# A change to a kernel

A Trainium2 kernel in raw Bass. Each change is traced through the code before it is run; then its result is given, and at the end why.

## The inputs

The reference program's inputs, by name, type and shape:

~~~text
x: float32 [32, 112, 256]
ctx_768: float32 [32, 375, 192]
L0_xattn_Wq: float32 [256, 1024]
L0_xattn_Wkv: float32 [192, 2048]
L0_xattn_Wproj: float32 [1024, 256]
L0_xattn_bproj: float32 [256]
L0_ffn_gate_w: float32 [256, 8]
L0_ffn_gate_up_w: float32 [8, 256, 1024]
L0_ffn_down_w: float32 [8, 512, 256]
~~~

## The kernel

This version passes the check below. Parts that the changes do not touch are left out, as marked.

~~~python
from contextlib import ExitStack
import numpy as np
import concourse.bass as bass
from concourse import mybir
from concourse.alu_op_type import AluOpType as ALU
F32 = mybir.dt.float32
F32R = mybir.dt.float32r
BF16 = mybir.dt.bfloat16
I32 = mybir.dt.int32
U32 = mybir.dt.uint32
ACT = mybir.ActivationFunctionType
AX = mybir.AxisListType
B, LQ, C = 32, 112, 256
LKV, CTX = 375, 192
H, DK = 16, 64
HD = H * DK
P = 128
NP = B // 2
KT, KR = 3, LKV // 3
LKE = LKV + 1
NJ = HD // P
HB = H // 2
HP = H // 2
HALF = HP // 2
NS = 4
# ... lines 26 to 28 left out
E, FF = 8, 512
TOK = B * LQ
CAP = TOK // P * P
assert CAP == TOK
STRIDE = CAP + P
NT = (2 * TOK + E * (P - 1)) // P
# ... lines 35 to 40 stand in the diff
    if odd:
        second = [("K", 2 * s + 1), ("q", s)] if s < 3 else [("q", s)]
    else:
        second = [("K", 2 * s + 1), ("q", HALF + s)] if s < 3 else [("xT", 0)]
# ... lines 45 to 47 left out
    return [(odd, s, part, kind, a) for part, items in enumerate((first, second, third)) for kind, a in items]
PAIR = [it for odd in (0, 1) for s in range(NS) for it in ahead(odd, s)]
assert len(PAIR) % 2 == 0 and [it[3] for it in PAIR[-2:]] == ["q", "V"]
# ... lines 51 to 53 left out
assert len(START) % 2 == 0
# ... lines 55 to 57 left out
class Ahead:
    def __init__(self, i):
        self.items = START if i is None else LAST if isinstance(i, int) and i == NP - 1 else PAIR
        k = 0 if i is None else i
        base = 0 if i is None else 1
        self.first = i is None
        self.n0 = base * len(START) + k * len(PAIR)
        self.split0 = base * n_split(START) + k * n_split(PAIR)
        self.v0 = base * (len(START) - n_split(START)) + k * (len(PAIR) - n_split(PAIR))
        self.bank0 = base * len(START) % 2
    def at(self, odd, step):
        return [[k for k, it in enumerate(self.items) if it[:3] == (odd, step, part)] for part in range(3)]
    def find(self, odd, kind, a):
        return [k for k, it in enumerate(self.items) if (it[0], it[3], it[4]) == (odd, kind, a)][0]
# ... lines 72 to 79 left out
    def split_in_pair_before(self, odd, kind, a):
        k = [n for n, it in enumerate(PAIR) if (it[0], it[3], it[4]) == (odd, kind, a)][0]
        return self.split0 - n_split(PAIR[k + 1:])
def known(v):
    return isinstance(v, int)
def there(v, end):
    return not known(v) or 0 <= v < end
def over_pairs(eng, body, first=1, end=NP - 1, tail=True):
    for i in range(first):
        body(i)
    with eng.Fori(first, end) as i:
        body(i)
    for i in range(end, NP):
        body(i)
# ... lines 94 to 101 stand in the diff
    return t[b] if known(b) else t[bass.ds(b, 1)].rearrange("o q c -> (o q) c")
def attention_and_experts(nc, x, ctx_in, Wq, Wkv, Wproj, bproj, gate_w, gate_up_w, down_w, out):
    tokens = out[0:TOK, :].rearrange("(b q) c -> b q c", q=LQ)
    bins = nc.dram_tensor("bins", [E * STRIDE + IDLE * P, W], F32).ap()
    with ExitStack() as stack:
        base = (nc.sbuf_base + 63) // 64 * 64
        size = (nc.sbuf_usable_end - base) // 64 * 64 - 64
        stack.enter_context(nc.sbuf_tensor("arena", [P, size // 4], F32))
        place = {"at": base + 64}
        def sb(name, shape, dt):
            bytes_ = int(np.prod(shape[1:])) * (2 if dt == BF16 else 4)
            t = nc.alloc_sbuf_tensor_at(name, shape, dt, offset=place["at"])
            place["at"] += (bytes_ + 31) // 32 * 32
            assert place["at"] <= base + size, name
            return t
        def sem(name):
            return stack.enter_context(nc.semaphore(name))
        ident = sb("ident", [P, P], F32)
        before = sb("before", [LQ, LQ], BF16)
        ones = sb("ones", [LQ, P], BF16)
        iota_e = sb("iota_e", [P, E], F32)
# ... lines 123 to 133 stand in the diff
        wgu_at = place["at"]
        raw = sb("raw", [P, 2, 2 * 2 * FF], F32)
        shared_from = place["at"]
        WqH = sb("WqH", [P, 2, HD], F32R)
        WqL = sb("WqL", [P, 2, HD], F32R)
        WkvH = sb("WkvH", [P, 2 * HD], F32R)
# ... lines 140 to 149 stand in the diff
        q_l = sb("q_l", [P, NJ, 2 * LQ], F32R)
        V = sb("V", [KR, KT, HD], F32)
# ... lines 152 to 158 stand in the diff
        bias = sb("bias", [LQ, C], F32)
        neg_max = sb("neg_max", [LQ, 4], F32)
        row_sum = sb("row_sum", [LQ, 2, HB], F32)
        inv_sum = sb("inv_sum", [LQ, HB], F32)
        inv_wide = sb("inv_wide", [LQ, HB * DK], F32)
        inv_rows = sb("inv_rows", [P, HALF * LQ], F32)
# ... lines 165 to 173 stand in the diff
        x_res = sb("x_res", [LQ, 2, C], F32)
# ... lines 175 to 181 stand in the diff
        minus_half = sb("minus_half", [LQ, 2], F32)
        hnT = sb("hnT", [P, 2, LQ], F32)
        neg_top = sb("neg_top", [LQ, 1], F32)
        gates = sb("gates", [LQ, E], F32)
# ... lines 186 to 189 left out
        chosen = sb("chosen", [LQ, E], BF16)
        bin_at = sb("bin_at", [LQ, E], F32)
        picked = sb("picked", [LQ, 2, E], F32)
        rank2 = sb("rank2", [LQ, 2], F32)
# ... lines 194 to 202 stand in the diff
        h_in = sb("h_in", [P, 4, W], F32)
        hT_h = sb("hT_h", [P, 2, 2, P], F32R)
        hT_l = sb("hT_l", [P, 2, 2, P], F32R)
        silu = sb("silu", [P, FF], F32)
        hid = sb("hid", [P, FF], F32)
        hidT = sb("hidT", [P, FJ, P], F32)
        y_out = sb("y_out", [P, 2, C], F32)
        assert place["at"] <= wd_at
        place["at"] = wd_at
        Wd = sb("Wd", [P, E, FJ, C], F32)
        place["at"] = scratch_at
# ... lines 214 to 218 left out
        t_te = sb("t_te", [P, NT, E], F32)
        t_tc = sb("t_tc", [P, NT, E], F32)
        e_of = sb("e_of", [P, NT], F32)
        prev = sb("prev", [P, NT], F32)
        within = sb("within", [P, NT], F32)
# ... lines 224 to 229 left out
        consts = sem("consts")
# ... lines 231 to 240 left out
        scores_made, max_done, exp_done = sem("scores_made"), sem("max_done"), sem("exp_done")
# ... lines 242 to 255 left out
        counts_made, binat_done, running_done = sem("counts_made"), sem("binat_done"), sem("running_done")
        picked_done, rank_done, row_done = sem("picked_done"), sem("rank_done"), sem("row_done")
        tsum_done, tinv_done = sem("tsum_done"), sem("tinv_done")
        hn_twin = sem("hn_twin")
# ... lines 260 to 279 stand in the diff
        @block.sync
        def _(sp):
            assert shared_from == wgu_at + 4 * 2 * 2 * 2 * FF
            def load_y(b, slot):
                cols = ctx_in[b:b + 1] if known(b) else ctx_in[bass.ds(b, 1)]
                cols = cols.rearrange("o c n -> (o c) n")
                sp.dma_start(y_sb[:, slot, 0, :], cols[0:P]).then_inc(y_in[slot], 16)
                sp.dma_start(y_sb[0:CT, slot, 1, :], cols[P:CTX]).then_inc(y_in[slot], 16)
                sp.dma_start(y_sb[CT:P, slot, 1, :], cols[P:CTX]).then_inc(y_in[slot], 16)
# ... lines 289 to 294 stand in the diff
            load_x(0)
            sp.dma_start(raw[0:CT, 1, :], Wkv[P:CTX, :]).then_inc(raw_in[1], 16)
            sp.dma_start(raw[CT:P, 1, :], Wkv[P:CTX, :]).then_inc(raw_in[1], 16)
            load_y(1, 1)
            sp.dma_start(gw[:], gate_w.rearrange("(k p) e -> p k e", p=P)).then_inc(small_in, 16)
            sp.dma_start(bias[:], bproj.rearrange("(o c) -> o c", o=1).to_broadcast([LQ, C])).then_inc(small_in, 16)
# ... lines 301 to 306 left out
            load_y(2, 0)
            sp.wait_ge(xn_done, 2)
            load_x(1)
            sp.wait_ge(y_lo, 2)
# ... lines 311 to 327 stand in the diff
                        if not known(b) or b >= 2:
                            sp.wait_ge(xb_done, b - 1)
                        sp.dma_start(x_res[:, odd, :], dram_at(x, b)).then_inc(xres_in[odd], 16)
                    if there(b - 1, B):
                        sp.wait_ge(x2_done, b)
                        sp.dma_start(dram_at(tokens, b - 1), x2[:, 1 - odd, :]).then_inc(x2_out[1 - odd], 16)
                    if not known(i) or i + 2 < NP:
# ... lines 335 to 337 left out
                    if odd and (not known(i) or i + 2 < NP):
                        sp.wait_ge(xn_done, 2 * (i + 2))
                        load_x(i + 2)
                    if known(i) and i == NP - 1 and odd:
                        sp.wait_ge(made, a.made(a.find(0, "q", 7)))
                        load_expert(sp, 1)
# ... lines 344 to 355 stand in the diff
            sp.wait_ge(x2_out[0], 16 * NP)
# ... lines 357 to 364 stand in the diff
                                  min_val=0, max_val=E * STRIDE + (IDLE - 1) * P)
                sp.dma_start(h_in[:, slot, :], bins[bass.ds(r, P), :]).then_inc(h_in_ld[slot], 16)
            for t in range(3):
                load_rows(t, t)
            def four_tiles(i):
                for k in range(4):
                    t = 4 * i + k
                    if there(t + 3, NT):
# ... lines 373 to 377 left out
            for k in range(2):
                sp.wait_ge(y_store[k], 16 * ((NT + 1 - k) // 2))
        @block.gpsimd
        def _(pool):
            pool.memset(pad_rows[:], 0.0).then_inc(consts, 1)
            pool.iota(dest[:], [[0, 2]], base=0, channel_multiplier=1,
                      allow_small_or_imprecise_dtypes=True).then_inc(consts, 1)
            pool.memset(ident[:], 0.0).then_inc(consts, 1)
            pool.memset(before[:], 1.0).then_inc(consts, 1)
            pool.memset(ones[:], 1.0).then_inc(consts, 1)
            pool.memset(le_mask[:], 1.0).then_inc(consts, 1)
            pool.memset(minus_half[:], -0.5).then_inc(consts, 1)
            pool.memset(running[:], 0.0).then_inc(consts, 1)
            pool.memset(tile_expert[:], 0).then_inc(consts, 1)
            for t in (yA_h, yA_l, yB):
                pool.memset(t[:, :, LKV:LKE].bitcast(F32), 0.0).then_inc(consts, 1)
            pool.iota(iota_e[:], [[1, E]], base=0, channel_multiplier=0,
                      allow_small_or_imprecise_dtypes=True).then_inc(consts, 1)
            pool.iota(iota_tile[:], [[P, CAP // P]], base=0, channel_multiplier=0,
# ... lines 397 to 408 stand in the diff
            pool.affine_select(out=le_mask[:], in_=le_mask[:], compare_op=ALU.is_ge, fill=0.0, base=0,
                               pattern=[[1, E], [-1, E]], channel_multiplier=0).then_inc(consts, 1)
            def norm_x(pair):
                pool.wait_ge(ag1, 2 * pair + 2)
                pool.sem_inc(passed, 1)
                pool.tensor_scalar(std1[:, :, 0], mv1[:, :, 1], EPS, None, ALU.add).then_inc(eps1, 1)
                pool.wait_ge(eps1, pair + 1)
                pool.tensor_tensor(std1[:, :, 1], std1[:, :, 0], minus_half[:, 0:2], ALU.pow).then_inc(rs1, 1)
                if not known(pair) or pair > 0:
                    a = Ahead(pair - 2 if not known(pair) or pair > 1 else None)
                    pool.wait_ge(made, a.made(a.find(int(a.first), "xT", 1)))
                pool.wait_ge(rs1, pair + 1)
                pool.sem_inc(passed, 1)
                for r in range(2):
                    pool.tensor_scalar(xn[:, r, :], x_sb[:, r, :], mv1[:, r, 0:1], std1[:, r, 1:2],
                                       ALU.subtract, ALU.mult).then_inc(xn_done, 1)
            norm_x(0)
            wp_hi, wp_lo = (t[:].rearrange("p k n -> p (k n)") for t in (WpH, WpL))
            pool.wait_ge(raw_in[1], 48)
# ... lines 428 to 444 stand in the diff
                pool.wait_ge(wgu_hi0, e + 1)
                lo_of_expert(e)
            def split_O(n, half, b):
# ... lines 448 to 455 left out
                pool.tensor_tensor(lo, O_now[:], hi.bitcast(F32), ALU.subtract).then_inc(OT_lo, 1)
            def split_y(b, slot, free):
# ... lines 458 to 463 left out
                pool.tensor_copy(yA_h[:, slot, 0:LKV], y_sb[:, slot, 0, :]).then_inc(y_hi, 1)
                pool.tensor_copy(yB[:, slot, 0:LKV], y_sb[:, slot, 1, :]).then_inc(y_hi, 1)
                pool.wait_ge(y_hi, 2 * b + 2)
                pool.tensor_tensor(yA_l[:, slot, 0:LKV], y_sb[:, slot, 0, :], yA_h[:, slot, 0:LKV].bitcast(F32),
                                   ALU.subtract).then_inc(y_lo, 1)
            split_y(1, 1, None)
            def pair(i):
                a = Ahead(i) if there(i, NP) else None
                for odd in (0, 1):
# ... lines 473 to 475 left out
                    if there(b, B):
# ... lines 477 to 481 left out
                        pool.tensor_tensor(x_bias[:, odd, :], x_res[:, odd, :], bias[:], ALU.add).then_inc(xb_done, 1)
                    if there(b - 1, B):
                        pool.wait_ge(ag2, b)
                        pool.sem_inc(passed, 1)
                        pool.tensor_scalar(std2[:, 0:1], mv2[:, 1:2], EPS, None, ALU.add).then_inc(eps2, 1)
# ... lines 487 to 490 left out
                        pool.wait_ge(rs2, b)
                        pool.sem_inc(passed, 1)
                        for k, signal in enumerate((hn_done, hn_twin)):
# ... lines 494 to 503 stand in the diff
                        split_y(b + 2, odd, (i + 2, a.made(a.find(odd, "V", (1, 2)))))
                    if not odd and (not known(i) or i + 1 < NP):
                        norm_x(i + 1)
                    if known(i) and i == NP - 1 and not odd:
                        split_expert(0)
# ... lines 509 to 518 stand in the diff
                for k in range(4):
                    t = 4 * i + k
                    if there(t - 1, NT):
                        pool.wait_ge(y_done, t)
# ... lines 523 to 526 left out
                        pool.indirect_dma_start(
                            out, bass.IndirectOffsetOnAxis(ap=dest_now[:, (k + 3) % 4:(k + 3) % 4 + 1], axis=0),
                            y_out[:, (k + 1) % 2, :], None, compute_op=ALU.add).then_inc(y_store[(k + 1) % 2], 16)
            over_tiles(pool, four_tiles)
        @block.scalar
        def _(act):
# ... lines 533 to 535 left out
            def evacuate(a, k):
                odd, step, part, kind, arg = a.items[k]
# ... lines 538 to 542 left out
                elif kind == "K":
                    nc.scalar.copy(K_h[:, arg, :], src[:, 0:LKE]).then_inc(hi_done, 1)
                elif kind == "q":
                    nc.scalar.copy(q_h[:, arg, :], src[:, 0:2 * LQ]).then_inc(hi_done, 1)
                else:
                    nc.scalar.copy(xT_h[:, :, arg * LQ:arg * LQ + LQ],
                                   src[:, 0:2 * LQ].rearrange("p (k q) -> p k q", k=2)).then_inc(hi_done, 1)
            def hi_of_experts(first, end):
                for e in range(first, end):
                    act.wait_ge(wgu_raw[e], 16)
                    nc.scalar.copy(Wgu[:, e, 0], Wgu[:, e, 1].bitcast(F32)).then_inc(wgu_hi, 1)
            a = Ahead(None)
            act.wait_ge(y_in[0], 48)
            nc.scalar.copy(yA_h[:, 0, 0:LKV], y_sb[:, 0, 0, :]).then_inc(y_hi, 1)
            nc.scalar.copy(yB[:, 0, 0:LKV], y_sb[:, 0, 1, :]).then_inc(y_hi, 1)
# ... lines 558 to 564 left out
            def weights_of(b, s, j):
                head = 4 * s + j
                act.wait_ge(max_done, H * b + head + 1)
                nc.scalar.activation(prob[:, j, :], S_ps[j][0:LQ, 0:LKV], ACT.Exp, bias=neg_max[:, j:j + 1],
                                     accum_out=row_sum[:, head // HB, head % HB:head % HB + 1]).then_inc(exp_done, 1)
            def turned(b, s, j):
                act.wait_ge(probT_made, H * b + 4 * s + j + 1)
# ... lines 572 to 577 left out
            def pair(i):
                a = Ahead(i) if there(i, NP) else None
                for odd in (0, 1):
                    b = 2 * i + odd
                    for s in range(NS):
                        first, second, third = a.at(odd, s) if a else ([], [], [])
# ... lines 584 to 586 left out
                        for k in first[:1]:
# ... lines 588 to 590 left out
                        for k in first[1:]:
# ... lines 592 to 600 left out
                        if there(b, B):
                            turned(b, s, 2)
                            turned(b, s, 3)
                        for k in third:
# ... lines 605 to 617 stand in the diff
            act.wait_ge(x2_out[0], 16 * NP)
            act.wait_ge(x2_out[1], 16 * NP + 16)
            act.wait_ge(scattered[0], 32 * NP)
            act.wait_ge(scattered[1], 32 * NP)
            def hi_of_rows(t, slot):
# ... lines 623 to 630 stand in the diff
                    if there(t, NT):
                        act.wait_ge(gate_made, t + 1)
                        if not known(t) or t >= 1:
                            act.wait_ge(hid_done, t)
# ... lines 635 to 640 stand in the diff
                            act.wait_ge(y_store[(k + 1) % 2], 16 * (2 * i + (k - 1) // 2))
                        act.wait_ge(dest_done, t)
                        nc.scalar.mul(y_out[:, (k + 1) % 2, :], down_ps[(k + 1) % 2][:, 0:C],
                                      share_now[:, (k + 3) % 4:(k + 3) % 4 + 1]).then_inc(y_done, 1)
            over_tiles(act, four_tiles)
        @block.vector
        def _(dve):
            def norm_x(pair):
                dve.wait_ge(x_in, 16 * (pair + 1))
                if not known(pair) or pair > 0:
                    dve.wait_ge(xn_done, 2 * pair)
                for r in range(2):
                    nc.vector.bn_stats(stat1[:, r, :], x_sb[:, r, :]).then_inc(st1, 1)
                for r in range(2):
                    dve.wait_ge(st1, 2 * pair + 1 + r)
                    dve.sem_inc(passed, 1)
                    nc.vector.bn_aggr(mv1[:, r, :], stat1[:, r, :]).then_inc(ag1, 1)
            def low_part(a, k):
                odd, step, part, kind, arg = a.items[k]
# ... lines 660 to 663 left out
                if kind == "K":
                    lo, ps, hi = K_l[:, arg, :], src[:, 0:LKE], K_h[:, arg, :]
                elif kind == "q":
                    lo, ps, hi = q_l[:, arg, :], src[:, 0:2 * LQ], q_h[:, arg, :]
                else:
                    lo, hi = xT_l[:, :, arg * LQ:arg * LQ + LQ], xT_h[:, :, arg * LQ:arg * LQ + LQ]
                    ps = src[:, 0:2 * LQ].rearrange("p (k q) -> p k q", k=2)
                nc.vector.tensor_tensor(lo, ps, hi.bitcast(F32), ALU.subtract).then_inc(lo_done, 1)
            def split_context(b, slot):
                dve.wait_ge(y_hi, 2 * b + 2)
                nc.vector.tensor_tensor(yB[CT:P, slot, 0:LKV], y_sb[CT:P, slot, 1, :], yB[CT:P, slot, 0:LKV].bitcast(F32),
                                        ALU.subtract).then_inc(yB_lo, 1)
            a = Ahead(None)
            dve.wait_ge(y_hi, 1)
            nc.vector.tensor_tensor(yA_l[:, 0, 0:LKV], y_sb[:, 0, 0, :], yA_h[:, 0, 0:LKV].bitcast(F32),
                                    ALU.subtract).then_inc(y_lo, 1)
# ... lines 680 to 682 left out
            nc.vector.tensor_tensor(WkvL[:], raw[:, 0, :], WkvH[:].bitcast(F32), ALU.subtract).then_inc(w_lo, 1)
            dve.wait_ge(w_hi, 2)
            nc.vector.tensor_tensor(WkvU[:], raw[:, 1, :], WkvT[:].bitcast(F32), ALU.subtract).then_inc(w_lo, 1)
# ... lines 686 to 688 left out
            nc.vector.scalar_tensor_tensor(WqL[:].rearrange("p k n -> p (k n)"), raw[:, 0, :], SCALE,
                                           WqH[:].rearrange("p k n -> p (k n)").bitcast(F32),
                                           ALU.mult, ALU.subtract).then_inc(w_lo, 1)
# ... lines 692 to 694 left out
            def invert_sums(n, half):
# ... lines 696 to 700 left out
                nc.vector.tensor_copy(inv_wide[:].rearrange("p (h d) -> p h d", h=HB),
                                      inv_sum[:].unsqueeze(2).to_broadcast([LQ, HB, DK])).then_inc(inv_done, 1)
# ... lines 703 to 708 left out
            def residual(i, b, slot):
# ... lines 710 to 713 left out
                nc.vector.tensor_tensor(x2[:, slot, :], C_ps[0:LQ, 0:C], x_bias[:, slot, :], ALU.add).then_inc(x2_done, 1)
                dve.wait_ge(x2_done, b + 1)
                nc.vector.bn_stats(stat2[:], x2[:, slot, :]).then_inc(st2, 1)
                dve.wait_ge(st2, b + 1)
                if not known(b) or b >= 1:
# ... lines 719 to 729 stand in the diff
                nc.vector.max(top[:], gates[:]).then_inc(top_done, 1)
                dve.wait_ge(top_done, b + 1)
                dve.sem_inc(passed, 1)
                nc.vector.max_index(top_i[:], top[:], gates[:]).then_inc(topi_done, 1)
            def mark(b, slot):
                dve.wait_ge(topi_done, b + 1)
                nc.vector.tensor_copy(top_f[:], top_i[:, 0:2]).then_inc(topf_done, 1)
                nc.vector.tensor_reduce(top_sum[:], top[:, 0:2], AX.X, ALU.add).then_inc(tsum_done, 1)
                dve.wait_ge(topf_done, b + 1)
                nc.vector.tensor_tensor(onehot[:], iota_e[0:LQ, :].unsqueeze(1).to_broadcast([LQ, 2, E]),
                                        top_f[:].unsqueeze(2).to_broadcast([LQ, 2, E]),
# ... lines 741 to 744 left out
                nc.vector.tensor_tensor(chosen[:], onehot[:, 0, :], onehot[:, 1, :], ALU.add).then_inc(chosen_done, 1)
                dve.wait_ge(tinv_done, b + 1)
                nc.vector.tensor_scalar(hn[:, slot, :, C + 1], top[:, 0:2], inv_top[:, 0:1], None, ALU.mult).then_inc(kept, 1)
                if not known(b) or b >= 1:
                    dve.wait_ge(next_dest, b)
                nc.vector.tensor_copy(hn[:, slot, :, C], dest[:]).then_inc(kept, 1)
                nc.vector.tensor_scalar(dest[:], dest[:], float(LQ), None, ALU.add).then_inc(next_dest, 1)
            def assign(b, slot):
                dve.wait_ge(counts_made, b + 1)
                nc.vector.tensor_tensor(bin_at[:], C_ps[0:LQ, 0:E], running[0:LQ, :], ALU.add).then_inc(binat_done, 1)
                dve.wait_ge(binat_done, b + 1)
                nc.vector.tensor_tensor(running[:], C_ps[:, E:2 * E], running[:], ALU.add).then_inc(running_done, 1)
                nc.vector.tensor_tensor(picked[:], onehot[:], bin_at[:].unsqueeze(1).to_broadcast([LQ, 2, E]),
                                        ALU.mult).then_inc(picked_done, 1)
                dve.wait_ge(picked_done, b + 1)
                nc.vector.tensor_reduce(rank2[:], picked[:], AX.X, ALU.add).then_inc(rank_done, 1)
                dve.wait_ge(rank_done, b + 1)
                nc.vector.scalar_tensor_tensor(bin_row[:, slot, :], top_f[:], float(STRIDE), rank2[:],
                                               ALU.mult, ALU.add).then_inc(row_done, 1)
            def most(b, s, j):
                dve.wait_ge(scores_made, H * b + 4 * s + j + 1)
                nc.vector.tensor_reduce(neg_max[:, j:j + 1], S_ps[j][0:LQ, 0:LKV],
                                        AX.X, ALU.max, negate=True).then_inc(max_done, 1)
            def turned(b, s, j):
                dve.wait_ge(probT_made, H * b + 4 * s + j + 1)
                nc.vector.tensor_copy(probT[:, j, :], S_ps[j][0:KR, 0:KT * LQ]).then_inc(probT_first, 1)
            def pair(i):
                a = Ahead(i) if there(i, NP) else None
                for odd in (0, 1):
                    b = 2 * i + odd
                    for s in range(NS):
                        first, second, third = a.at(odd, s) if a else ([], [], [])
# ... lines 777 to 792 left out
                        for k in first:
# ... lines 794 to 805 left out
                        if s == 2 and not odd and (not known(i) or i + 1 < NP):
                            norm_x(i + 1)
                        if s == 3 and there(b - 1, B):
                            choose(b - 1)
                        for k in third:
# ... lines 811 to 820 stand in the diff
                done[0] += 1
# ... lines 822 to 828 stand in the diff
            step(nc.vector.tensor_tensor(t_ee[:], n_tiles[:].unsqueeze(1).to_broadcast([P, E, E]), le_mask[:], ALU.mult))
            step(nc.vector.tensor_reduce(cum[:], t_ee[:], AX.X, ALU.add))
            step(nc.vector.tensor_tensor(cum_ex[:], cum[:], n_tiles[:], ALU.subtract))
            step(nc.vector.tensor_tensor(t_te[:], cum[:].unsqueeze(1).to_broadcast([P, NT, E]),
                                         iota_t[:].unsqueeze(2).to_broadcast([P, NT, E]), ALU.is_le))
            step(nc.vector.tensor_reduce(e_of[:], t_te[:], AX.X, ALU.add))
            step(nc.vector.tensor_tensor(t_tc[:], t_te[:], cum[:].unsqueeze(1).to_broadcast([P, NT, E]), ALU.mult))
            step(nc.vector.tensor_reduce(prev[:], t_tc[:], AX.X, ALU.max))
            step(nc.vector.tensor_tensor(within[:], iota_t[:], prev[:], ALU.subtract))
            step(nc.vector.tensor_scalar(within[:], within[:], float(P), None, ALU.mult))
# ... lines 839 to 845 stand in the diff
                                        hT_h[:, slot].rearrange("p k n -> p (k n)").bitcast(F32),
                                        ALU.subtract).then_inc(hT_lo, 1)
            def keep_dest(t, i, slot):
                if not known(t) or t >= 4:
                    dve.wait_ge(y_store[slot % 2], 16 * i)
                nc.vector.tensor_copy(dest_now[:, slot:slot + 1], h_in[:, slot, C:C + 1])
                nc.vector.tensor_copy(share_now[:, slot:slot + 1], h_in[:, slot, C + 1:C + 2]).then_inc(dest_done, 1)
            lo_of_rows(0, 0)
            keep_dest(0, 0, 0)
            def four_tiles(i):
                for k in range(4):
                    t = 4 * i + k
                    if there(t - 1, NT):
                        dve.wait_ge(hidT_made, t)
                        nc.vector.tensor_copy(hidT[:].rearrange("p j n -> p (j n)"), hidT_ps[:]).then_inc(hidT_done, 1)
                    if there(t + 1, NT):
                        lo_of_rows(t + 1, (k + 1) % 2)
                        keep_dest(t + 1, 2 * i + (k - 3) // 2 + 1, (k + 1) % 4)
                    if there(t, NT):
# ... lines 865 to 870 stand in the diff
            mm = nc.tensor.matmul
            def split_product(dst, pairs):
                todo = [(w, m) for wh, wl, mh, ml in pairs for w, m in ((wh, mh), (wh, ml), (wl, mh))]
                for n, (w, m) in enumerate(todo):
                    last = mm(dst, w, m, start=n == 0, stop=n == len(todo) - 1)
                return last
            def make(a, k, pair):
                odd, step, part, kind, arg = a.items[k]
                dst = A_ps[a.bank(k)]
                if not a.first or k >= 2:
# ... lines 881 to 885 left out
                    elif k == 1:
# ... lines 887 to 890 left out
                if kind == "xT":
                    pe.wait_ge(xn_done, 2 * (0 if a.first else pair + 1) + arg + 1)
                    for t in range(2):
                        last = nc.tensor.transpose(dst[:, t * LQ:t * LQ + LQ], xn[:, arg, t * P:t * P + P],
                                                   ident[0:LQ, 0:LQ])
                elif kind == "K":
                    if arg == 0:
                        pe.wait_ge(y_lo, 1 if a.first else 2 * pair + odd + 2)
                        pe.wait_ge(yB_lo, 1 if a.first else 2 * pair + odd + 2)
                    c = slice(arg * P, arg * P + P)
                    last = product_ctx(dst[:, 0:LKE], c, slot, slice(0, LKE), True)
                elif kind == "q":
                    if arg == 0:
                        pe.wait_ge(lo_done, a.split(a.find(1 if a.first else 0, "xT", 1)))
                        if a.first:
                            pe.wait_ge(w_lo, 3)
                    c = slice(arg * P, arg * P + P)
                    last = split_product(dst[:, 0:2 * LQ], [(WqH[:, t, c], WqL[:, t, c], xT_h[:, t, :], xT_l[:, t, :])
# ... lines 909 to 916 left out
            def product_ctx(dst, c, slot, rows, weights_stay):
                todo = [(WkvH[:, c], yA_h[:, slot, rows]), (WkvH[:, c], yA_l[:, slot, rows]),
                        (WkvL[:, c], yA_h[:, slot, rows]), (WkvT[:, c], yB[:, slot, rows]),
                        (WkvU[:, c], yB[:, slot, rows])]
                for n, (w, y) in enumerate(todo):
# ... lines 922 to 924 left out
            pe.wait_ge(consts, N_CONSTS)
# ... lines 926 to 930 left out
            def scores(a, odd, s):
                if odd:
                    pe.wait_ge(lo_done, a.split(a.find(0, "K", 2 * s + 1)))
                elif s < 2:
# ... lines 935 to 939 left out
                for k in range(2):
                    p = 2 * s + k
                    for n, (w, m) in enumerate(todo):
                        for r in range(2):
                            rows = slice(r * DK, r * DK + DK)
                            last = mm(S_ps[2 * k + r][0:LQ, 0:LKE], w[rows, p, q], m[rows, p, :],
                                      start=n == 0, stop=n == len(todo) - 1)
                            if n == len(todo) - 1:
                                last.then_inc(scores_made, 1)
            def turn_prob(b, s, k):
                for j in (2 * k, 2 * k + 1):
                    pe.wait_ge(exp_done, H * b + 4 * s + j + 1)
# ... lines 952 to 955 left out
            def weigh(a, odd, s, b):
# ... lines 957 to 963 left out
                for k in range(2):
                    p = 2 * s + k
                    pe.wait_ge(probT_second if k else probT_first, 2 * NS * b + 2 * s + 2)
# ... lines 967 to 979 left out
            def project(b):
# ... lines 981 to 984 left out
                split_product(C_ps[0:LQ, 0:C], [(OT_h[:, j, :], OT_l[:, j, :], WpH[:, j, :], WpL[:, j, :])
# ... lines 986 to 1011 left out
            def pair(i):
                a = Ahead(i) if there(i, NP) else None
                for odd in (0, 1):
                    b = 2 * i + odd
                    for s in range(NS):
                        first, second, third = a.at(odd, s) if a else ([], [], [])
                        if there(b, B):
                            scores(a, odd, s)
                        for k in first[:1]:
# ... lines 1021 to 1025 left out
                        for k in first[1:]:
# ... lines 1027 to 1051 left out
            over_pairs(pe, pair)
            pe.wait_ge(plan, N_PLAN)
# ... lines 1054 to 1059 left out
            def experts_from(i, first, n):
                c = 4 * i + first + 1
                return nc.values_load_multi_w_load_instructions(
                    tile_expert[0:1, c:c + n] if known(i) else tile_expert[0:1, bass.ds(c, n)],
                    engines=(mybir.EngineType.PE,), min_val=0, max_val=E - 1)[1]
            def hidden(dst, e, slot, half):
                c = slice(half * FF, half * FF + FF)
                return split_product(dst, [(hT_h[:, slot, j, :], hT_l[:, slot, j, :], Wgu[:, e, 0, j, c], Wgu[:, e, 1, j, c])
# ... lines 1068 to 1079 stand in the diff
                for k in range(4):
                    t = 4 * i + k
                    if k == 1:
                        experts += experts_from(i, 3, 2)
                    if there(t - 1, NT):
# ... lines 1085 to 1087 left out
                        for j in range(FJ):
                            last = nc.tensor.transpose(hidT_ps[:, j * P:j * P + P], hid[:, j * P:j * P + P], ident[:])
                        last.then_inc(hidT_made, 1)
                    if there(t + 1, NT):
                        turn_rows(i if k < 3 else i + 1, t + 1, (k + 1) % 4)
                    if there(t, NT):
# ... lines 1094 to 1096 left out
                    if there(t - 1, NT):
                        pe.wait_ge(hidT_done, t)
                        if known(t) and t == 1:
                            pe.wait_ge(wd_early, 16)
                            pe.wait_ge(wd_in, 16)
                        if not known(t) or t >= 3:
                            pe.wait_ge(y_done, t - 2)
                        for j in range(FJ):
                            last = mm(down_ps[(k + 1) % 2][:, 0:C], hidT[:, j, :], Wd[:, experts[k], j, :],
                                      start=j == 0, stop=j == FJ - 1)
                        last.then_inc(down_made, 1)
                    if there(t + 1, NT):
# ... lines 1109 to 1112 left out
def kernel(**inputs):
# ... lines 1114 to 1121 left out
    out = nc.dram_tensor("out", (TOK + P, C), F32, kind="ExternalOutput").ap()
    attention_and_experts(nc, *args, out)
    r = run_bass_kernel_spmd(nc, [arrays], core_ids=[0])
    return r.results[0]["out"][0:TOK].reshape(B, LQ, C)
~~~

## The check

Each version is built for the chip and then run in the instruction-level simulator with its race detector on. The run must end, and the outputs must be finite and agree with the reference within bounds. A version can fail by a data race, a semaphore race, a deadlock, NaN or inf, wrong values, a read of memory that it has not written, or a refusal by the build. The simulator fills memory that was never written with NaN and refuses most reads of bytes that still belong to an earlier tile.

## Change 1, to the kernel above

~~~diff
--- before.py
+++ after.py
@@ -35,6 +35,7 @@
 assert NT % 4 == 3
 IDLE = NT - 2 * TOK // P
 FJ = FF // P
+OPEN = 2
 W = C + 2
 def ahead(odd, s):
     first = [("K", 2 * s), ("V", ((0, 2), (1, 0), (1, 2))[s]) if s < 3 else ("K", 7)]
@@ -94,8 +95,9 @@
     if tail:
         body(NP)
 def over_tiles(eng, body):
-    body(0)
-    with eng.Fori(1, NT // 4) as i:
+    for i in range(OPEN):
+        body(i)
+    with eng.Fori(OPEN, NT // 4) as i:
         body(i)
     body(NT // 4)
 def dram_at(t, b):
@@ -123,11 +125,9 @@
         le_mask = sb("le_mask", [P, E, E], F32)
         iota_tile = sb("iota_tile", [P, CAP // P], F32)
         iota_t = sb("iota_t", [P, NT], F32)
-        iota_p = sb("iota_p", [P, E], F32)
         running = sb("running", [P, E], F32)
         tile_row = sb("tile_row", [P, NT], I32)
         tile_expert = sb("tile_expert", [P, NT + 5], I32)
-        pad_row = sb("pad_row", [P, E], I32)
         dest = sb("dest", [LQ, 2], F32)
         dest_now = sb("dest_now", [P, 4], I32)
         share_now = sb("share_now", [P, 4], F32)
@@ -140,10 +140,6 @@
         WkvL = sb("WkvL", [P, 2 * HD], F32R)
         WkvT = sb("WkvT", [P, 2 * HD], F32R)
         WkvU = sb("WkvU", [P, 2 * HD], F32R)
-        y_sb = sb("y_sb", [P, 2, 2, LKV], F32)
-        yA_h = sb("yA_h", [P, 2, LKE], F32R)
-        yA_l = sb("yA_l", [P, 2, LKE], F32R)
-        yB = sb("yB", [P, 2, LKE], F32R)
         K_h = sb("K_h", [P, NJ, LKE], F32R)
         K_l = sb("K_l", [P, NJ, LKE], F32R)
         q_h = sb("q_h", [P, NJ, 2 * LQ], F32R)
@@ -152,7 +148,9 @@
         prob = sb("prob", [LQ, 4, LKV], F32)
         probT = sb("probT", [KR, 4, KT * LQ], F32)
         x_sb = sb("x_sb", [LQ, 2, C], F32)
-        assert place["at"] >= shared_from + (E - 1) * 2 * 2 * 2 * FF * 4
+        expert_bytes = 2 * 2 * 2 * FF * 4
+        assert place["at"] <= shared_from + (E - 1) * expert_bytes
+        place["at"] = shared_from + (E - 1) * expert_bytes
         WpH = sb("WpH", [P, NJ, C], F32R)
         WpL = sb("WpL", [P, NJ, C], F32R)
         gw = sb("gw", [P, 2, E], F32)
@@ -165,9 +163,6 @@
         O_now = sb("O_now", [P, HALF * LQ], F32)
         OT_h = sb("OT_h", [P, NJ, LQ], F32R)
         OT_l = sb("OT_l", [P, NJ, LQ], F32R)
-        xn = sb("xn", [LQ, 2, C], F32)
-        xT_h = sb("xT_h", [P, 2, 2 * LQ], F32R)
-        xT_l = sb("xT_l", [P, 2, 2 * LQ], F32R)
         stat1 = sb("stat1", [LQ, 2, 6], F32)
         mv1 = sb("mv1", [LQ, 2, 2], F32)
         std1 = sb("std1", [LQ, 2, 2], F32)
@@ -175,7 +170,7 @@
         x_bias = sb("x_bias", [LQ, 2, C], F32)
         x2 = sb("x2", [LQ, 2, C], F32)
         hn = sb("hn", [LQ, 2, 2, W], F32)
-        pad_rows = sb("pad_rows", [P, E, W], F32)
+        pad_rows = sb("pad_rows", [P, W], F32)
         stat2 = sb("stat2", [LQ, 6], F32)
         mv2 = sb("mv2", [LQ, 2], F32)
         std2 = sb("std2", [LQ, 2], F32)
@@ -194,9 +189,17 @@
         bin_row = sb("bin_row", [LQ, 2, 2], I32)
         top_sum = sb("top_sum", [LQ, 1], F32)
         inv_top = sb("inv_top", [LQ, 1], F32)
-        part1_end = place["at"]
         wd_at = base + size - E * FJ * C * 4
-        early = -(-(part1_end - wd_at) // (FJ * C * 4))
+        assert place["at"] <= wd_at
+        early = 2
+        place["at"] = wd_at + early * FJ * C * 4
+        y_sb = sb("y_sb", [P, 2, 2, LKV], F32)
+        yA_h = sb("yA_h", [P, 2, LKE], F32R)
+        yA_l = sb("yA_l", [P, 2, LKE], F32R)
+        yB = sb("yB", [P, 2, LKE], F32R)
+        xn = sb("xn", [LQ, 2, C], F32)
+        xT_h = sb("xT_h", [P, 2, 2 * LQ], F32R)
+        xT_l = sb("xT_l", [P, 2, 2 * LQ], F32R)
         place["at"] = wgu_at
         Wgu = sb("Wgu", [P, E, 2, 2, 2 * FF], F32R)
         scratch_at = place["at"]
@@ -260,20 +263,19 @@
         kept, next_dest = sem("kept"), sem("next_dest")
         scattered = [sem("scattered0"), sem("scattered1")]
         pads_ready = sem("pads_ready")
-        idle_out, pads_out, pads_late = sem("idle_out"), sem("pads_out"), sem("pads_late")
+        idle_out, prefilled = sem("idle_out"), [sem("prefilled0"), sem("prefilled1")]
         plan = sem("plan")
         wd_early, wd_in = sem("wd_early"), sem("wd_in")
         wgu_raw = [sem(f"wgu_raw{e}") for e in range(E)]
-        wgu_hi, wgu_hi0 = sem("wgu_hi"), sem("wgu_hi0")
-        wgu_lo = [sem("wgu_lo_pool"), sem("wgu_lo_dve")]
+        wgu_hi, wgu_hi0, wgu_ready = sem("wgu_hi"), sem("wgu_hi0"), sem("wgu_ready")
         dest_done = sem("dest_done")
         h_in_ld = [sem(f"h_in{k}") for k in range(4)]
         hT_made, hT_hi, hT_lo = sem("hT_made"), sem("hT_hi"), sem("hT_lo")
         gate_made, up_made, silu_done, hid_done = sem("gate_made"), sem("up_made"), sem("silu_done"), sem("hid_done")
         hidT_made, hidT_done, down_made, y_done = sem("hidT_made"), sem("hidT_done"), sem("down_made"), sem("y_done")
         y_store = [sem("y_store0"), sem("y_store1")]
-        N_CONSTS = 19
-        N_PLAN = 14
+        N_CONSTS = 18
+        N_PLAN = 13
         block = stack.enter_context(nc.Block())
         def load_expert(eng, e):
             eng.dma_start(Wgu[:, e, 1].bitcast(F32), gate_up_w[e].rearrange("(k p) n -> p k n", p=P)).then_inc(wgu_raw[e], 16)
@@ -289,6 +291,11 @@
             def load_x(pair):
                 rows = x[bass.ds(2 * pair, 2)] if not known(pair) else x[2 * pair:2 * pair + 2]
                 sp.dma_start(x_sb[:], rows.rearrange("b q c -> q b c")).then_inc(x_in, 16)
+            blocks = bins[0:E * STRIDE, :].rearrange("(e n p) w -> n p e w", e=E, p=P)
+            def prefill(k, slot):
+                rows = blocks[k:k + 1] if known(k) else blocks[bass.ds(k, 1)]
+                sp.dma_start(rows.rearrange("o p e w -> (o p) e w"),
+                             pad_rows[:].unsqueeze(1).to_broadcast([P, E, W])).then_inc(prefilled[slot], 16)
             sp.sem_inc(x2_out[1], 16)
             load_y(0, 0)
             sp.dma_start(raw[:, 0, :], Wkv[0:P, :]).then_inc(raw_in[0], 16)
@@ -311,17 +318,18 @@
             sp.wait_ge(yB_lo, 2)
             load_y(3, 1)
             sp.wait_ge(pads_ready, 1)
-            for k in range(IDLE):
-                r = E * STRIDE + k * P
-                sp.dma_start(bins[r:r + P, :], pad_rows[:, k, :]).then_inc(idle_out, 16)
+            sp.dma_start(bins[E * STRIDE:E * STRIDE + IDLE * P, :].rearrange("(n p) w -> p n w", p=P),
+                         pad_rows[:].unsqueeze(1).to_broadcast([P, IDLE, W])).then_inc(idle_out, 16)
+            for k in range(2):
+                prefill(k, k)
             def pair(i):
                 a = Ahead(i)
                 if known(i) and i == NP - 2:
                     sp.wait_ge(w_lo, 3)
                     sp.wait_ge(wp_done, 2)
                     load_expert(sp, 0)
-                    sp.dma_start(Wd[:, early:E].rearrange("p e k n -> p (e k) n"),
-                                 down_w[early:E].rearrange("e (k p) n -> p (e k) n", p=P)).then_inc(wd_early, 16)
+                    sp.dma_start(Wd[:, 0:early].rearrange("p e k n -> p (e k) n"),
+                                 down_w[0:early].rearrange("e (k p) n -> p (e k) n", p=P)).then_inc(wd_early, 16)
                 for odd in (0, 1):
                     b = 2 * i + odd
                     if there(b, B):
@@ -344,12 +352,12 @@
                         sp.wait_ge(made, a.n0 + len(a.items))
                         for e in (2, 3):
                             load_expert(sp, e)
-            over_pairs(sp, pair, 1, NP - 2)
-            sp.wait_ge(plan, 1)
-            pad_starts = nc.values_load_multi_w_load_instructions(
-                pad_row[0:1, E // 2:E], engines=(mybir.EngineType.SP,), min_val=0, max_val=E * STRIDE - P)[1]
-            for e, start in zip(range(E // 2, E), pad_starts):
-                sp.dma_start(bins[bass.ds(start, P), :], pad_rows[:, e, :]).then_inc(pads_late, 16)
+                        sp.dma_start(Wd[:, early:E].rearrange("p e k n -> p (e k) n"),
+                                     down_w[early:E].rearrange("e (k p) n -> p (e k) n", p=P)).then_inc(wd_in, 16)
+                    if there(b + 2, STRIDE // P):
+                        sp.wait_ge(prefilled[odd], 16 * (i + 1))
+                        prefill(b + 2, odd)
+            over_pairs(sp, pair, 1, NP - 3)
             sp.wait_ge(plan, N_PLAN)
             sp.wait_ge(counts_made, B)
             sp.wait_ge(gates_done, B)
@@ -357,8 +365,6 @@
             sp.wait_ge(x2_out[1], 16 * NP + 16)
             sp.wait_ge(scattered[0], 32 * NP)
             sp.wait_ge(scattered[1], 32 * NP)
-            sp.wait_ge(pads_out, 16 * (E // 2))
-            sp.wait_ge(pads_late, 16 * (E // 2))
             sp.wait_ge(idle_out, 16 * IDLE)
             def load_rows(t, slot):
                 r = sp.value_load(tile_row[0:1, t:t + 1] if known(t) else tile_row[0:1, bass.ds(t, 1)],
@@ -397,12 +403,10 @@
                       allow_small_or_imprecise_dtypes=True).then_inc(consts, 1)
             pool.iota(iota_t[:], [[1, NT]], base=0, channel_multiplier=0,
                       allow_small_or_imprecise_dtypes=True).then_inc(consts, 1)
-            pool.iota(iota_p[:], [[STRIDE, E]], base=0, channel_multiplier=1,
-                      allow_small_or_imprecise_dtypes=True).then_inc(consts, 1)
             pool.wait_ge(consts, N_CONSTS - 3)
             pool.affine_select(out=ident[:], in_=ident[:], compare_op=ALU.not_equal, fill=1.0, base=0,
                                pattern=[[-1, P]], channel_multiplier=1).then_inc(consts, 1)
-            pool.iota(pad_rows[:, :, C:C + 1], [[0, E], [1, 1]], base=TOK, channel_multiplier=1,
+            pool.iota(pad_rows[:, C:C + 1], [[1, 1]], base=TOK, channel_multiplier=1,
                       allow_small_or_imprecise_dtypes=True).then_inc(pads_ready, 1)
             pool.affine_select(out=before[:], in_=before[:], compare_op=ALU.is_gt, fill=0.0, base=0,
                                pattern=[[1, LQ]], channel_multiplier=-1).then_inc(consts, 1)
@@ -428,17 +432,21 @@
             pool.tensor_copy(wp_hi, raw[:, 1, :]).then_inc(wp_done, 1)
             pool.wait_ge(wp_done, 1)
             pool.tensor_tensor(wp_lo, raw[:, 1, :], wp_hi.bitcast(F32), ALU.subtract).then_inc(wp_done, 1)
-            def scatter(b, slot):
+            def scatter(b, slot, blocks_before):
                 pool.wait_ge(row_done, b + 1)
                 pool.wait_ge(hn_twin, b + 1)
                 pool.wait_ge(kept, 2 * b + 2)
+                even, odd = ((b + 2) // 2, (b + 1) // 2) if known(b) else blocks_before
+                pool.wait_ge(prefilled[0], 16 * (min(even, 15) if known(b) else even))
+                if not known(b) or b >= 1:
+                    pool.wait_ge(prefilled[1], 16 * (min(odd, 14) if known(b) else odd))
                 pool.sem_inc(passed, 1)
                 for k in range(2):
                     pool.indirect_dma_start(bins, bass.IndirectOffsetOnAxis(ap=bin_row[:, slot, k:k + 1], axis=0),
                                             hn[:, slot, k, :], None).then_inc(scattered[slot], 16)
             def lo_of_expert(e):
                 pool.tensor_tensor(Wgu[:, e, 1], Wgu[:, e, 1].bitcast(F32), Wgu[:, e, 0].bitcast(F32),
-                                   ALU.subtract).then_inc(wgu_lo[0], 1)
+                                   ALU.subtract).then_inc(wgu_ready, 1)
             def split_expert(e):
                 pool.wait_ge(wgu_raw[e], 16)
                 pool.tensor_copy(Wgu[:, e, 0], Wgu[:, e, 1].bitcast(F32)).then_inc(wgu_hi0, 1)
@@ -494,10 +502,7 @@
                             pool.tensor_scalar(hn[:, 1 - odd, k, 0:C], x2[:, 1 - odd, :], mv2[:, 0:1], std2[:, 1:2],
                                                ALU.subtract, ALU.mult).then_inc(signal, 1)
                     if there(b - 2, B):
-                        scatter(b - 2, odd)
-                    if known(i) and i == NP and not odd:
-                        pool.wait_ge(wgu_hi, 4)
-                        lo_of_expert(5)
+                        scatter(b - 2, odd, (i, i - 1 + odd))
                     if there(b, B):
                         split_O(2 * b, 0, b)
                     if there(b, B) and (not known(i) or i + 1 < NP):
@@ -509,10 +514,6 @@
                     if known(i) and i == NP - 1 and odd:
                         split_expert(1)
             over_pairs(pool, pair, 2)
-            pool.wait_ge(plan, 1)
-            for e in range(E // 2):
-                pool.indirect_dma_start(bins, bass.IndirectOffsetOnAxis(ap=pad_row[:, e:e + 1], axis=0),
-                                        pad_rows[:, e, :], None).then_inc(pads_out, 16)
             for slot in range(2):
                 pool.wait_ge(x2_out[slot], 16 * NP + 16 * slot)
             def four_tiles(i):
@@ -605,13 +606,15 @@
                             evacuate(a, k)
                         if s % 2 and there(b, B):
                             copy_inverses(2 * b + s // 2)
+                        if known(i) and i == NP - 1 and odd and s == NS - 1:
+                            act.wait_ge(scores_made, B * H)
+                            for e in (4, 5):
+                                load_expert(act, e)
                         if known(i) and i == NP and not odd and s == 0:
                             act.wait_ge(pv_made, B * NS)
-                            for e in range(4, E):
+                            for e in (6, 7):
                                 load_expert(act, e)
-                            hi_of_experts(2, 6)
-                        if known(i) and i == NP and not odd and s == 3:
-                            hi_of_experts(6, E)
+                            hi_of_experts(2, 4)
             over_pairs(act, pair)
             act.wait_ge(plan, N_PLAN)
             act.wait_ge(counts_made, B)
@@ -623,8 +626,6 @@
                 act.wait_ge(hT_made, t + 1)
                 nc.scalar.copy(hT_h[:, slot].rearrange("p k n -> p (k n)"), hT_ps[:, 0:2 * P]).then_inc(hT_hi, 1)
             hi_of_rows(0, 0)
-            act.dma_start(Wd[:, 0:early].rearrange("p e k n -> p (e k) n"),
-                          down_w[0:early].rearrange("e (k p) n -> p (e k) n", p=P)).then_inc(wd_in, 16)
             def four_tiles(i):
                 for k in range(4):
                     t = 4 * i + k
@@ -635,6 +636,8 @@
                         nc.scalar.activation(silu[:], gate_ps[k % 2][:], ACT.Silu).then_inc(silu_done, 1)
                     if there(t + 1, NT):
                         hi_of_rows(t + 1, (k + 1) % 2)
+                    if known(t) and t + 4 < E:
+                        hi_of_experts(t + 4, t + 5)
                     if there(t - 1, NT):
                         act.wait_ge(down_made, t)
                         if not known(t) or t >= 3:
@@ -719,11 +722,12 @@
                     dve.wait_ge(hn_twin, b)
                 dve.sem_inc(passed, 1)
                 nc.vector.bn_aggr(mv2[:], stat2[:]).then_inc(ag2, 1)
-            def lo_of_experts(first, end):
-                for e in range(first, end):
-                    dve.wait_ge(wgu_hi, e - 1)
-                    nc.vector.tensor_tensor(Wgu[:, e, 1], Wgu[:, e, 1].bitcast(F32), Wgu[:, e, 0].bitcast(F32),
-                                            ALU.subtract).then_inc(wgu_lo[1], 1)
+            def lo_of_expert(e):
+                dve.wait_ge(wgu_hi, e - 1)
+                if e == 2:
+                    dve.wait_ge(wgu_ready, 2)
+                nc.vector.tensor_tensor(Wgu[:, e, 1], Wgu[:, e, 1].bitcast(F32), Wgu[:, e, 0].bitcast(F32),
+                                        ALU.subtract).then_inc(wgu_ready, 1)
             def choose(b):
                 dve.wait_ge(gates_done, b + 1)
                 dve.sem_inc(passed, 1)
@@ -811,10 +815,6 @@
                             low_part(a, k)
                         if s == 3 and there(b, B) and (not known(i) or i + 1 < NP):
                             split_context(b + 2, odd)
-                        if known(i) and i == NP and not odd and s == 1:
-                            lo_of_experts(2, 4)
-                        if known(i) and i == NP and not odd and s == 3:
-                            lo_of_experts(4, 5)
             over_pairs(dve, pair)
             done = [0]
             def step(ins):
@@ -822,7 +822,6 @@
                 ins.then_inc(plan, 1)
                 dve.wait_ge(plan, done[0])
             dve.wait_ge(running_done, B)
-            step(nc.vector.tensor_tensor(pad_row[:], iota_p[:], running[:], ALU.add))
             step(nc.vector.tensor_tensor(t_cmp[:], running[:].unsqueeze(2).to_broadcast([P, E, CAP // P]),
                                          iota_tile[:].unsqueeze(1).to_broadcast([P, E, CAP // P]), ALU.is_gt))
             step(nc.vector.tensor_reduce(n_tiles[:], t_cmp[:], AX.X, ALU.add))
@@ -839,7 +838,6 @@
             step(nc.vector.scalar_tensor_tensor(tile_row[:], e_of[:], float(STRIDE), within[:], ALU.mult, ALU.add))
             step(nc.vector.tensor_scalar(tile_expert[:, 1:NT + 1], e_of[:], float(E - 1), None, ALU.min))
             assert done[0] == N_PLAN
-            lo_of_experts(6, E)
             def lo_of_rows(t, slot):
                 dve.wait_ge(hT_hi, t + 1)
                 nc.vector.tensor_tensor(hT_l[:, slot].rearrange("p k n -> p (k n)"), hT_ps[:, 0:2 * P],
@@ -865,6 +863,8 @@
                         dve.wait_ge(silu_done, t + 1)
                         dve.wait_ge(up_made, t + 1)
                         nc.vector.tensor_tensor(hid[:], up_ps[k % 2][:], silu[:], ALU.mult).then_inc(hid_done, 1)
+                    if known(t) and t + 2 < E:
+                        lo_of_expert(t + 2)
             over_tiles(dve, four_tiles)
         @block.tensor
         def _(pe):
@@ -1068,12 +1068,14 @@
                                            for j in range(2)])
             def gate(t, e, slot):
                 pe.wait_ge(hT_lo, t + 1)
+                if known(t) and t < 4 * OPEN:
+                    pe.wait_ge(wgu_ready, e + 1)
+                elif known(t) and t == 4 * OPEN:
+                    pe.wait_ge(wgu_ready, E)
                 if not known(t) or t >= 2:
                     pe.wait_ge(silu_done, t - 1)
                 hidden(gate_ps[slot][:], e, slot, 0).then_inc(gate_made, 1)
             turn_rows(0, 0, 0)
-            for k, lo_parts in enumerate((3, E - 3)):
-                pe.wait_ge(wgu_lo[k], lo_parts)
             gate(0, experts_from(0, 0, 1)[0], 0)
             def four_tiles(i):
                 experts = experts_from(i, -1, 4)
~~~

### Trace

1. The diff, hunk by hunk.
   - `OPEN = 2`; `over_tiles` unrolls two bodies, then loops from 2.
   - `iota_p` and `pad_row` go.
   - `y_sb`, `yA_h`, `yA_l`, `yB`, `xn`, `xT_h`, `xT_l` move to `wd_at + early * FJ * C * 4`, with `early = 2`. `WpH` starts at the end of expert 7. `pad_rows` shrinks to `[P, W]`.
   - Semaphores: `pads_out` and `pads_late` become `prefilled[0..1]`; `wgu_lo` becomes `wgu_ready`. `N_CONSTS` is 18, `N_PLAN` 13.
   - SP: `prefill` writes one block of 128 rows in every expert's bin. The idle rows go out in one DMA. `Wd` loads are regrouped, and the pad DMAs and their waits go.
   - Pool: one iota removed, the pad iota reshaped, `scatter` waits on `prefilled`, pad scatters removed.
   - ACT: experts 4 to 7 load in two places; high parts move into the tile loop; its `Wd` load goes.
   - DVE: `lo_of_expert` joins the tile loop; the `pad_row` step goes.
   - PE: `gate` waits on `wgu_ready`.

2. Constants. TOK = 32·112 = 3584, CAP = 3584, STRIDE = 3712 = 29·128. NT = (7168 + 1016)//128 = 63, so `assert NT % 4 == 3` holds. IDLE = 63 − 56 = 7.
   - Pool's increments before its first wait are nine (eight memsets and the dest iota), three zero-column memsets and three iotas: 15 = N_CONSTS − 3.
   - One of 14 plan steps goes, so N_PLAN 13 agrees.

3. Space. In the shared region, weights take 49152 bytes, K 24064, q 14336, V 12288, prob 6016, probT 5376 and x_sb 2048: 113280 in all, below 7·16384 = 114688. The moved buffers take 6016 + 9024 + 2048 + 3584 = 20672, below the 24576 left above the first two experts of `Wd`. The total under `assert place["at"] <= wd_at` depends on unprinted allocations and on the base, so it cannot be formed.

4. Does a scatter ever land in a block that is not yet prefilled? Batch b ranks at most 112(b+1) − 1, so it reaches block b at most.
   - b = 0 waits for one even block: block 0.
   - b = 1 waits for one even and one odd block: 0 and 1.
   - b = 2 waits for two and one: blocks 0, 2, 1.
   - In the loop `(i, i - 1 + odd)` with b = 2i + odd − 2 equals the same formula.
   - b = 31 is capped at 15 and 14, which is all 29 blocks.
   Pads and data are therefore ordered by `pool.wait_ge(prefilled[0], ...)` and its partner.

5. Does one semaphore serve two prefills in flight? SP runs `sp.wait_ge(prefilled[odd], 16 * (i + 1))` before `prefill(b + 2, odd)`. At i = 0, even: wait 16, issue block 2. At i = 12, odd: wait 208, issue block 27. At i = 13, even: block 28; odd gives 29, which `there` rejects. The loop end `NP - 3` = 13 makes these i known. Each slot has one DMA in flight, which satisfies the Trainium skill's DMA page on one semaphore per in-flight slot.

6. Operands of the new DMAs. The destination `[P, E, W]` keeps 258 contiguous elements, and the source repeats by a zero step, which the same page permits for a source. `pad_rows` column C is written by the iota that raises `pads_ready`, and SP waits for that first.

7. Idle rows, count by count. Before, `for k in range(IDLE)` issued seven DMAs, each with `.then_inc(idle_out, 16)`: 112. After, a single
   `sp.dma_start(bins[E * STRIDE:E * STRIDE + IDLE * P, :].rearrange("(n p) w -> p n w", p=P), ...).then_inc(idle_out, 16)`
   raises it by 16. The increment is given by the instruction, not by the number of rows or descriptors. The printed wait is the unchanged context line `sp.wait_ge(idle_out, 16 * IDLE)`, that is 112. Could other increments make up the 96? The semaphore was at exactly 112 under the passing code, the diff adds no other increment of it, and `prefill` raises `prefilled[slot]`. The value stays at 16. SP stops at this wait before the first `load_rows`.

8. Consequences of step 7. `h_in_ld[...]` is never raised, since only `load_rows` on SP raises it, so the row tiles never reach `h_in`. `for t in range(3): load_rows(t, t)` is not reached, nor is the final wait on `y_store`. The run cannot end on any schedule.

9. Is a race met earlier? The late `Wd[:, early:E]` load overwrites `y_sb`, `yA`, `yB`, `xn` and `xT`.
   - It follows `sp.wait_ge(made, a.n0 + len(a.items))` in the last pair, so PE has finished every product and transpose that reads yA, yB, xn and xT.
   - `y_sb` is read by the splits, whose `y_lo` and `yB_lo` PE waits for before K.
   - The early load goes to bytes above the assert on `wd_at`, below `y_sb`, so nothing else uses them in part 1.

10. Experts on ACT. Expert 4's raw half is shared bytes 57344 to 65536 (K_h and K_l); expert 5's is 73728 to 81920 (q_h and q_l). `act.wait_ge(scores_made, B * H)` ends their readers. Experts 6 and 7 lie over q_l, V, prob, probT and x_sb, behind `act.wait_ge(pv_made, B * NS)`.

11. `wgu_ready` counts. Pool raises it for experts 0 and 1, and DVE's `if e == 2: dve.wait_ge(wgu_ready, 2)` keeps its increments after those, so value e + 1 means experts 0 to e are ready. DVE at t = 0 to 5 makes experts 2 to 7, with `wgu_hi` at least e − 1; ACT gives 2 from experts 2 and 3, then one per tile for t = 0 to 3. `gate` at tile 8 waits for all eight. This order has no hole in the printed lines.

12. Weighing. The layout, the prefill order and the expert pipeline close. One fault remains and it is certain: `idle_out` reaches 16 while SP waits for 112, independent of data and schedule. No earlier race or refusal appears in the printed lines. The unsummed part-1 total is only a possible refusal. The expected result is a hang on SP ahead of the expert tiles.

Verdict before the run: it deadlocks (chance of passing: 3 in 100).

### Result

The version deadlocked.

~~~text
DeadlockException: Deadlock detected!
simulate(): machine quiescent with 20 timeline(s) still parked — deadlock:
  core 0 I-1112: parked on SemWait { wait: SyncWait { sync_type: semaphore, id: 205, ant_name: Some("y_done"), wait_mode: sem_ge_imm, wait_value: Some(1), wait_reg: None }, receive_overhead_ns: 8 }
  core 0 I-1997: parked on SemWait { wait: SyncWait { sync_type: semaphore, id: 195, ant_name: Some("hT_made"), wait_mode: sem_ge_imm, wait_value: Some(1), wait_reg: None }, receive_overhead_ns: 8 }
  core 0 I-3263: parked on SemWait { wait: SyncWait { sync_type: semaphore, id: 196, ant_name: Some("hT_hi"), wait_mode: sem_ge_imm, wait_value: Some(1), wait_reg: None }, receive_overhead_ns: 7 }
[cut]
~~~

## Trying a fix

Step 7 found this fault. The printed waits, `hT_made` at 1, `hT_hi` at 1 and `y_done` at 1, are the row pipeline that starves while SP sits at `idle_out` for 112. The wait must count the single DMA, so 16; the merged transfer stays.

~~~diff
--- before.py
+++ after.py
@@ -366,5 +366,5 @@
             sp.wait_ge(scattered[0], 32 * NP)
             sp.wait_ge(scattered[1], 32 * NP)
-            sp.wait_ge(idle_out, 16 * IDLE)
+            sp.wait_ge(idle_out, 16)
             def load_rows(t, slot):
                 r = sp.value_load(tile_row[0:1, t:t + 1] if known(t) else tile_row[0:1, bass.ds(t, 1)],
~~~

One DMA raises `idle_out` to 16, and the full count still means that all seven idle blocks landed, so `load_rows` starts. No space or plan count changes. The new risk is the expert pipeline, which never ran: `wgu_ready` against a register count `e + 1`, high and low parts made between tiles, and the regrouped `Wd` loads. Their counts close in the printed lines, and every `prefilled` threshold is reachable, so a pass is likely. Chance of passing: 86 in 100.

The patched version passed the check.

The run confirms that a wait for 16 ends the hang. It does not prove any other hunk alone, and the patched version was not run on a chip. The patch cures the fault and gives up nothing. The forecast's "which never ran" is too wide: `hi_of_experts(2, 4)` and `split_expert` stand before the stop. `gate` is a place to mend, since a routing that leaves experts 0 and 1 empty would stop PE. For such a routing the forecast's "Their counts close" is false, and the patch leaves that fault in place.

## Why change 1 failed

The rule comes from the code: `.then_inc(idle_out, 16)` adds 16 once per DMA, whatever the number of rows. Before the change, `for k in range(IDLE)` protected the wait by issuing one DMA per idle block. The wait for 16 is sound, since the Trainium skill's DMA page says that the full 16 means all data has landed. By the same count a chip's SP would wait for ever and the run would time out (not run).

The trace in hindsight. The forecast was right, by the real cause. Step 7 decided it and holds, and step 8 followed it to the row loads. Step 11's "no hole" is too wide: `gate` waits for `wgu_ready` at e + 1, while DVE makes expert t + 2 only after the `silu_done` of tile t, so a routing that left experts 0 and 1 empty would stop PE at tile 0. Step 12's claim that the expert pipeline closes is too wide for the same reason. Step 5's "makes these i known" holds for i = 13 but not for i = 12, which runs inside the loop; this does no harm, since block 27 exists. The pass of the patched version shows, for the simulator and the inputs of the check, that the space total that step 3 could not form fits, and it met no fault in the prefill order of steps 4 and 5, the overlays of steps 9 and 10 or the `wgu_ready` counts of step 11. Steps 3 and 9 leaned in part on left-out lines. No second fault showed in the run.

To carry over. When several DMAs are merged into one, recount the increments on their semaphore and compare the new total with every wait on it, the unchanged ones included.
